# A change to a kernel

A Trainium2 kernel in raw Bass. Each change is traced through the code before it is run; then its result is given, and at the end why.

## The inputs

From the reference program:

~~~python
kernel_name = 'mk_adaln_d1_jaxref_r4_70e246'
_drawn_inputs = setup_inputs
def setup_inputs(seed: int=0):
    np.random.seed(seed)
    _w = jnp.asarray
    def _L0_attn_setup():
        import jax, jax.numpy as jnp
        import numpy as np
        N_HEADS = 16
        D_MODEL = 256
        SEQ_LEN = 512
        BATCH = 4
        key = jax.random.key(seed)
        k1, k2, k3 = jax.random.split(key, 3)
        std = 1.0 / np.sqrt(D_MODEL)
        x = jax.random.normal(k1, (BATCH, SEQ_LEN, D_MODEL), dtype=jnp.float32)
        w_qkv = std * jax.random.normal(k2, (D_MODEL, 3 * D_MODEL), dtype=jnp.float32)
        w_o = std * jax.random.normal(k3, (D_MODEL, D_MODEL), dtype=jnp.float32)
        return {'x': x, 'w_qkv': w_qkv, 'w_o': w_o}
    _L0_attn_in = _L0_attn_setup()
    def _L0_ffn_setup():
        import jax, jax.numpy as jnp
        import numpy as np
        N_EXPERTS = 8
        TOP_K = 2
        D_MODEL = 256
        HIDDEN = 1024
        ROUTED_H = 256
        BATCH, SEQ = (2, 1024)
        key = jax.random.key(seed)
        ks = jax.random.split(key, 8)
        std = 0.02
        return {'x': jax.random.normal(ks[0], (BATCH, SEQ, D_MODEL), dtype=jnp.float32), 'w12': std * jax.random.normal(ks[1], (N_EXPERTS, 2 * ROUTED_H, D_MODEL), dtype=jnp.float32), 'w3': std * jax.random.normal(ks[2], (N_EXPERTS, D_MODEL, ROUTED_H), dtype=jnp.float32), 'shared_w1': std * jax.random.normal(ks[3], (HIDDEN, D_MODEL), dtype=jnp.float32), 'shared_w2': std * jax.random.normal(ks[4], (HIDDEN, D_MODEL), dtype=jnp.float32), 'shared_w3': std * jax.random.normal(ks[5], (D_MODEL, HIDDEN), dtype=jnp.float32), 'router_w': std * jax.random.normal(ks[6], (N_EXPERTS, D_MODEL), dtype=jnp.float32), 'expert_bias': jnp.zeros((N_EXPERTS,), dtype=jnp.float32)}
    _L0_ffn_in = _L0_ffn_setup()
    _L0_c = _w((lambda *s: np.random.randn(*s).astype(np.float32) * 0.05)(8, 256))
    _L0_wmod = _w((lambda *s: np.random.randn(*s).astype(np.float32) * 0.05)(256, 6 * 256) * 256 ** (-0.5))
    _d = {'L0_attn_x': _L0_attn_in['x'], 'L0_attn_w_qkv': _L0_attn_in['w_qkv'], 'L0_attn_w_o': _L0_attn_in['w_o'], 'L0_ffn_w12': _L0_ffn_in['w12'], 'L0_ffn_w3': _L0_ffn_in['w3'], 'L0_ffn_shared_w1': _L0_ffn_in['shared_w1'], 'L0_ffn_shared_w2': _L0_ffn_in['shared_w2'], 'L0_ffn_shared_w3': _L0_ffn_in['shared_w3'], 'L0_ffn_router_w': _L0_ffn_in['router_w'], 'L0_ffn_expert_bias': _L0_ffn_in['expert_bias'], 'L0_c': _L0_c, 'L0_wmod': _L0_wmod}
    _x0 = _d['L0_attn_x']
    _d['L0_attn_x'] = jax.random.normal(jax.random.fold_in(jax.random.key(seed), 1), (8, 1024, 256), dtype=_x0.dtype)
    del _x0
    return _d
def setup_inputs(seed=0):
    import zlib
    import numpy as np
    out = dict(_drawn_inputs(seed))
    spreads = {'L0_ffn_expert_bias': (0.0, 0.8)}
    factors = {'L0_ffn_w12': 8.0,
     'L0_ffn_w3': 8.0,
     'L0_ffn_shared_w1': 6.794,
     'L0_ffn_shared_w2': 6.728,
     'L0_ffn_shared_w3': 6.709,
     'L0_ffn_router_w': 8.0}
    for name, (base, spread) in spreads.items():
        noise = np.random.default_rng([zlib.crc32(name.encode()), seed]).standard_normal(out[name].shape)
        drawn = base * np.exp(spread * noise) if base else spread * noise
        out[name] = jnp.asarray(drawn.astype(out[name].dtype))
    for name, factor in factors.items():
        out[name] = (out[name] * factor).astype(out[name].dtype)
    return out
~~~

## The kernel

This version passes the check below. Parts that the changes do not touch are left out, as marked.

~~~python
from contextlib import ExitStack
import concourse.bass as bass
from concourse import mybir
ALU = mybir.AluOpType
ACT = mybir.ActivationFunctionType
AX = mybir.AxisListType
F32 = mybir.dt.float32
U32 = mybir.dt.uint32
I32 = mybir.dt.int32
BF16 = mybir.dt.bfloat16
F16 = mybir.dt.float16
P = 128
B, T, D = 8, 1024, 256
NH, HD = 16, 16
NT, NF = T // P, D // P
GH = 4
NG = NH // GH
VW = HD + 1
NE, RH, SH = 8, 256, 1024
# ... lines 20 to 22 left out
NEG = -1e30
# ... lines 24 to 29 left out
ROW_HALF = 64
PAIRS = GH // 2
QC = 256
NQ = T // QC
UNIT = [(g, c, kt) for g in range(NG) for c in range(NQ) for kt in range(2 * c + 2)]
SLOTS = len(UNIT)
GROUP = SLOTS // NG
STEPS = NG * NQ
STEP_END = [max(t for t, (g, c, _) in enumerate(UNIT) if g * NQ + c == n) for n in range(STEPS)]
DIAGS = 2 * STEPS
RING = 8
# ... lines 41 to 58 stand in the diff
RT = ROWS // P
ROUND = (B - 1, 1)
LIST = tuple(n * T + ROWS for n in ROUND)
LISTS = (0, NE * LIST[0] + ROWS)
LIST_ROWS = LISTS[1] + NE * LIST[1] + ROWS
TILES = tuple((n * T * TOPK + NE * (ROWS - 1)) // ROWS for n in ROUND)
# ... lines 65 to 78 left out
TAIL = (
    (5, "ot", 0), (6, "ot", 1),
    (9, "op", 0), (10, "rest", 0), (11, "var", 0), (12, "norm2", 0, 0), (13, "norm2", 0, 1), (14, "halves", 0),
    (16, "ln", 0), (17, "low", 0), (18, "router", 0), (20, "route", 0), (22, "rank", 0), (24, "place", 0),
    (19, "up", 0), (21, "up", 1), (24, "up", 2), (26, "up", 3), (29, "up", 4), (31, "up", 5), (34, "up", 6), (36, "up", 7),
    (39, "down", 0), (42, "down", 1), (45, "down", 2), (48, "down", 3), (49, "store", 0),
    (43, "op", 1), (44, "rest", 1), (45, "var", 1), (46, "norm2", 1, 0), (47, "norm2", 1, 1), (48, "halves", 1),
    (51, "ln", 1), (52, "low", 1), (53, "router", 1), (55, "route", 1), (57, "rank", 1), (59, "place", 1),
    (54, "up", 8), (56, "up", 9), (59, "up", 10), (61, "up", 11), (63, "up", 12), (65, "up", 13), (68, "up", 14), (70, "up", 15),
    (73, "down", 4), (75, "down", 5),
    (8, "load_gb"), (8, "load_x", 1),
)
SPILL_AT = {1: [("down", -2)], 3: [("down", -1)], 4: [("store", -1)]}
HEAD_AT = {
    29: [("load_x1",)],
    33: [("spread1", 0)], 34: [("spread1", 1)], 35: [("norm1",)],
    38: [("turn", 0)], 40: [("turn", 1)],
    47: [("qk", 0)], 50: [("qk", 1)], 62: [("qk", 2)], 67: [("v", 0)], 71: [("v", 1)],
}
ALWAYS_AT = {8: [("qk", 3)], 51: [("load_x", 0)], 52: [("load_gates",)]}
# ... lines 99 to 101 left out
for t, kind, *at in TAIL:
    if kind == "up":
# ... lines 104 to 113 left out
END_FFN = [[("up", 0)]] + [[("hid", k - 1), ("up", k)] for k in range(1, 8)] + [[("hid", 7)]] + [[("down", k)] for k in range(4)]
END_FFN += [[("up", 8), ("store", 0)]] + [[("hid", k - 1), ("up", k)] for k in range(9, 16)] + [[("hid", 15)]] + [[("down", k)] for k in range(4, 8)]
END_FFN += [[("store", 1)]]
END_AT = [
    [("fetch", 4), ("fetch", 5), ("fetch", 6), ("fetch", 7)],
    [("down", -2)], [("ot", 0), ("ot", 1)], [("down", -1)], [("store", -1), ("load_gb",), ("load_x", 1)], [("op", 0), ("rest", 0)], [("begin",)],
    [("var", 0)], [("norm2", 0, 0)], [("norm2", 0, 1)], [("halves", 0), ("op", 1), ("rest", 1)], [("var", 1)], [("ln", 0), ("low", 0), ("norm2", 1, 0)],
    [("norm2", 1, 1)], [("router", 0), ("halves", 1)], [("route", 0)], [], [("ln", 1), ("low", 1)], [("rank", 0), ("place", 0)], [("router", 1), ("scatter", 0)],
# ... lines 122 to 124 left out
for n, items in enumerate(END_FFN):
# ... lines 126 to 140 left out
PARTS_OF = {"up": 6, "down": 3}
def tile_step(i):
    return [("xr", i + 2)] * (i + 2 < ALL_TILES) + [("tup", i + 1)] * (i + 1 < ALL_TILES) + [("ty", i)] + [("tlo", i + 1)] * (i + 1 < ALL_TILES)
def work(v):
    units, tail, spill, head = BODY[v]
    out = []
    for t in range(SLOTS if units else LAG + 2):
        if units:
            out.append(("scores", t))
        u = t - LAG
        if (units and u >= 0) or (tail and u < 0):
            out.append(("values", u))
# ... lines 153 to 189 left out
    if not units:
        begun = 0
        for n, items in enumerate(END_AT):
# ... lines 193 to 204 left out
        assert len(END_AT) - begun <= END_STEPS
    return out
BODY = {"first": (True, False, False, True), "second": (True, True, False, True), "loop": (True, True, True, True),
        "last": (True, True, True, False), "end": (False, True, True, False)}
WORK = {v: work(v) for v in BODY}
# ... lines 210 to 219 stand in the diff
LAST_USES.update({("xr", END_STEPS + 1): 0, ("tup", END_STEPS): 1, ("ty", END_STEPS - 1): 2})
def use_of(step):
    return step[:3] if step[0] == "max" else step[:2]
def buffers(v, was):
    now, free, owner, took, after = 0, [0] * BUFFERS, list(was), {}, {}
    closed = set(was)
    for kind, *at in WORK[v]:
        for of, reader in READER.items():
            if reader == kind and (of, at[0]) in took:
                free[took[(of, at[0])]] = now + READ[of]
                closed.add((of, at[0]))
        use = use_of((kind, *at))
        if kind in RINGED and use not in took:
            open_ = [i for i in range(BUFFERS) if owner[i] in closed]
            i = min(open_, key=lambda i: (max(free[i], now), free[i], i))
            if use in LAST_USES:
                i = LAST_USES[use]
                assert i in open_, use
            now = max(now, free[i])
# ... lines 239 to 245 stand in the diff
BEFORE = {"start": None, "first": "start", "second": "first", "loop": "second", "last": "loop", "end": "last"}
for v in BEFORE:
    USES[v], AFTER[v], LEFT[v] = buffers(v, LEFT[BEFORE[v]])
assert LEFT["loop"] == LEFT["second"]
DVE_SETUP = 30
DVE_FIRST = 33
# ... lines 252 to 258 stand in the diff
    list_dram = nc.dram_tensor("lists", [LIST_ROWS, RW // 2], F32).ap()
    ffn_parts = nc.dram_tensor("ffn_parts", [NE, P, 2 * UW], F16).ap()
    x_v = x.rearrange("b (t p) d -> b p t d", p=P)
    acc_v = acc_dram[0:B * T, :].rearrange("(b t p) d -> b p t d", b=B, p=P)
    spare_v = acc_dram[B * T:, :].rearrange("(r t p) d -> r p t d", r=2, p=P)
    with ExitStack() as ctx:
        def sb(name, shape, dt):
            return ctx.enter_context(nc.sbuf_tensor(name, shape, dt))
# ... lines 267 to 276 left out
        feat1 = sb("feat1", [P, NF, T], F32)
# ... lines 278 to 282 left out
        silu_h = sb("silu_h", [P, 2, 512], F32)
        o_raw = sb("o_raw", [P, 2, QC], F32)
        wqk_sb = sb("wqk_sb", [P, NG, NF, P], F32)
        wv_sb = sb("wv_sb", [P, NF, D], F32)
        wo_sb = sb("wo_sb", [P, NF, D], F32)
        rw_sb = sb("rw_sb", [P, 2, NF, NE], F16)
# ... lines 289 to 297 stand in the diff
        max_bf = sb("max_bf", [P, 2, SHIFT, PAIRS, NT], F16)
        l_inv = sb("l_inv", [P, 2, 2 * GH], F32)
        stats = sb("stats", [P, NT, 6], F32)
        mean_var = sb("mean_var", [P, NT, 2], F32)
        rstd = sb("rstd", [P, 3, NT], F32)
# ... lines 303 to 352 left out
        in_feat1 = feat1[:, :, :].rearrange("p f n -> p (f n)")
# ... lines 354 to 375 left out
        weights_in, pool_set, gates_stored = sem("weights_in"), sem("pool_set"), sem("gates_stored")
# ... lines 377 to 391 left out
        max_full, max_read, max_ready, max_turned = sem("max_full"), sem("max_read"), sem("max_ready"), sem("max_turned")
# ... lines 393 to 415 left out
        def apart(engine):
            engine.sem_inc(waits_apart, 1)
# ... lines 418 to 451 left out
        def _(sp):
# ... lines 453 to 463 left out
            def stack(hb, g):
                sp.wait_ge(part_low, at_group(hb, g))
                for i in range(len(Q_PART)):
                    for s in range(2):
                        to, of = slice(ROW_HALF * s + HD * i, ROW_HALF * s + HD * i + HD), HD * PAIRS * s
                        sp.dma_start(q_stack[to, g, :, :], parts[of:of + HD * PAIRS, g % 2, Q_PART[i], :]).then_inc(stacked[g], 16)
                        sp.dma_start(k_stack[to, g, :, :], parts[64 + of:64 + of + HD * PAIRS, g % 2, K_PART[i], :]).then_inc(stacked[g], 16)
# ... lines 471 to 494 left out
            def batch(b, v):
                f = b - 1
                units, tail, spill, head = BODY[v]
                for kind, *at in WORK[v]:
# ... lines 499 to 549 left out
                    elif kind == "load_x":
                        if at[0] == 1:
                            if spill:
                                sp.wait_ge(out_ready, at_down(f, -1))
                                apart(sp)
                            load_x(f, 1)
                        else:
                            if tail:
                                sp.wait_ge(out_ready, at_down(f, 3))
                                apart(sp)
                            load_x(b, 0)
                    elif kind == "load_gates":
                        if tail:
                            sp.wait_ge(norm2_ready, at_half(f, 1))
                            apart(sp)
                        load_gates(b)
                    elif kind == "load_gb":
                        if spill:
                            sp.wait_ge(out_scaled, at_down(f, -1))
                            apart(sp)
# ... lines 570 to 606 left out
        def _(pool):
            gp = nc.gpsimd
            gp.memset(ident[:, :], 0.0).then_inc(pool_set, 1)
            gp.memset(mask[:, :], 0.0).then_inc(pool_set, 1)
            gp.memset(v_sb[:, :, :], 1.0).then_inc(pool_set, 1)
            for e in range(NE):
                gp.memset(desc[:, e:e + 1], float(NE - e)).then_inc(pool_set, 1)
            gp.memset(tri[:, :], 1.0).then_inc(pool_set, 1)
            gp.memset(ones[:, :], 1.0).then_inc(pool_set, 1)
            gp.memset(carry[:, :], 0.0).then_inc(pool_set, 1)
            for r in range(2):
                for e in range(NE):
                    gp.memset(list_at[:, r, e:e + 1], float(LISTS[r] + e * LIST[r])).then_inc(pool_set, 1)
            gp.iota(tile_i[:, :], [[1, TILES[0]]], 0, 0).then_inc(pool_set, 1)
            gp.iota(ids[:, :, :].rearrange("p b t -> p (b t)"), [[P, B * NT]], 0, 1).then_inc(pool_set, 1)
            gp.iota(pad_ids[:, :, :].rearrange("p r t -> p (r t)"), [[P, 2 * RT]], B * T, 1).then_inc(pool_set, 1)
            gp.memset(hot_all[:, :, :], 0.0).then_inc(pool_set, 1)
            gp.memset(eps[:, :], EPS).then_inc(pool_set, 1)
            gp.memset(max_part[:, :, :, :], NEG).then_inc(pool_set, 1)
            pool.wait_ge(pool_set, 12 + 3 * NE)
            for b in range(B):
# ... lines 628 to 637 stand in the diff
                pool.wait_ge(exp_done, at_unit(b, t))
                apart(pool)
                p = probs[:, t % RING, :].rearrange("p (j n) -> p j n", j=GH)[:, :, lo:lo + P]
                gp.affine_select(p, p, [[0, GH], [1, P]], ALU.is_ge, 0.0, 0, -1).then_inc(masked, 1)
            def row_halves(f, h):
                pool.wait_ge(row_high, at_half(f, h))
                t = slice(4 * h, 4 * h + 4)
                gp.tensor_tensor(rows16[:, t, D:2 * D], norm[:, t, :], rows16[:, t, 0:D], ALU.subtract).then_inc(row_low, 1)
            def row_rest(f, h):
                pool.wait_ge(score_ready, at_half(f, h))
                apart(pool)
                t = slice(4 * h, 4 * h + 4)
                gp.tensor_scalar(row_scores[:, t, :], score[:, t, :], 1.0 / (W_SCALE * GB_SCALE), None, ALU.mult).then_inc(row_known, 1)
                gp.tensor_copy(rows16[:, t, HOT_AT:SCORE_AT], hot_all[:, bass.ds(f, 1), :].to_broadcast([P, 4, 2 * B])).then_inc(row_known, 1)
                gp.tensor_copy(row_ids[:, t, :], ids[:, bass.ds(f, 1), t].rearrange("p o t -> p t o")).then_inc(row_known, 1)
            def scatter(f, m):
                h = m // 4
                if m % 4 == 0:
                    pool.wait_ge(slots_ready, at_half(f, h))
                    apart(pool)
                    pool.wait_ge(row_known, f * 6 + (3 * h + 3))
                    apart(pool)
                    pool.wait_ge(row_low, at_half(f, h))
                    apart(pool)
                for n in range(2 * m, 2 * m + 2):
                    gp.indirect_dma_start(list_dram, bass.IndirectOffsetOnAxis(ap=slot_now[:, n % TOPK, n // TOPK:n // TOPK + 1], axis=0),
                                          rows32[:, n // TOPK, :], None).then_inc(listed_done, 16)
            def make_pads(r):
                if r == 1:
                    pool.wait_ge(listed_done, at_half(B - 2, 0) * LISTED)
                    gp.memset(pad_rows, 0.0).then_inc(pads_made, 1)
# ... lines 669 to 671 left out
                gp.tensor_copy(row_ids[:, 0:RT, :], pad_ids[:, r, :].unsqueeze(2)).then_inc(pads_made, 1)
            def add_tile(i):
# ... lines 674 to 678 left out
                for t in range(RT):
                    gp.indirect_dma_start(acc_dram, bass.IndirectOffsetOnAxis(ap=tile_id[i % 4][:, t:t + 1], axis=0),
                                          tile_out[i % 2][:, t, :], None, compute_op=ALU.add).then_inc(added[r], 16)
            def low(f, k):
                pool.wait_ge(hidden_high, at_up(f, k))
                gp.tensor_tensor(hidden[:, 1, k % 8, :], silu_h[:, k % 2, :], hidden[:, 0, k % 8, :], ALU.subtract).then_inc(hidden_low, 1)
            def add_rest(f, k):
                pool.wait_ge(out_scaled, at_down(f, k))
                gp.tensor_tensor(norm[:, k % NT, :], norm[:, k % NT, :], x_sb[:, k % NT, :], ALU.add).then_inc(out_ready, 1)
            def move_v(b):
                pool.wait_ge(values_done, at_unit(b, -1))
                apart(pool)
                pool.wait_ge(v_ready, at_half(b, 1))
                apart(pool)
                to = v_sb[:, :, (NH - GH) * VW:NH * VW].rearrange("p t (h d) -> p t h d", d=VW)[:, :, :, 0:HD]
                gp.tensor_copy(to, v_last[:, :, :].rearrange("p t (h d) -> p t h d", d=HD)).then_inc(v_moved, 1)
            def batch(b, v):
                f = b - 1
                units, tail, spill, head = BODY[v]
                for kind, *at in WORK[v]:
                    if kind == "scores" and is_diag(at[0]):
# ... lines 700 to 715 left out
                    elif kind == "down" and at[1] == PARTS_OF["down"] - 1:
                        add_rest(f, at[0])
            for _ in range(2):
# ... lines 719 to 728 left out
        def _(act):
# ... lines 730 to 732 left out
            act.wait_ge(pool_set, POOL_SET)
            def modulate(to, src, f, done):
                sc.activation(to, src, ACT.Identity, bias=mod_col[:, f:f + 1], scale=mod_col[:, 2 + f:3 + f]).then_inc(done, 1)
# ... lines 736 to 749 left out
            def part_hi(hb, v, g):
# ... lines 751 to 755 left out
                sc.activation(parts[:, g % 2, 0, :], buffer_of(v, ("qk", g))[:, :], ACT.Copy, scale=QK_SCALE).then_inc(part_high, 1)
# ... lines 757 to 767 left out
            def exps(b, v, t):
                _, c, kt = UNIT[t]
# ... lines 770 to 773 left out
                of = buffer_of(v, ("scores", t))[:, :].rearrange("p (j n) -> p j n", j=GH)
                to = probs[:, t % RING, :].rearrange("p (j n) -> p j n", j=GH)
                sc.activation(to[:, :, lo:QC], of[:, :, lo:QC], ACT.Exp, scale=SCALE / QK_SCALE ** 2).then_inc(exp_done, 1)
            def share(n):
# ... lines 778 to 781 left out
                sc.activation(to, stage[n % 2], ACT.Copy, scale=W_SCALE).then_inc(w_high, 1)
            def silu(f, v, k):
                act.wait_ge(hidden_low, at_up(f, k))
                act.wait_ge(up_full, at_up(f, k))
                of = buffer_of(v, ("up", k))[:, 0:512]
                if v == "end":
                    sc.activation(silu_h[:, k % 2, :], of, ACT.Silu, scale=1.0 / W_SCALE).then_inc(silu_ready, 1)
                else:
                    sc.activation(silu_h[:, k % 2, :], of, ACT.Tanh, scale=0.5 / W_SCALE).then_inc(silu_ready, 1)
            def hide(f, v, k):
# ... lines 792 to 799 left out
                sc.activation(hidden[:, 0, k % 8, :], silu_h[:, k % 2, :], ACT.Copy).then_inc(hidden_high, 1)
            def row_halves(f, v, h):
                if h == 0 or v in ("last", "end"):
                    act.wait_ge(head_turned, at_half(min(f + 1, B - 1), 1) if isinstance(f, int) else at_half(f + 1, 1))
# ... lines 804 to 812 left out
            def take_rows(i, of):
                act.wait_ge(tile_turned, at_tile(i))
                sc.activation(tile_feat[i % 2].rearrange("p a f n -> p (a f n)"), of[:, 0:4 * ROWS], ACT.Copy)
                sc.activation(tile_hot[i % 4], of[0:2 * B, 4 * ROWS:5 * ROWS], ACT.Copy).then_inc(tile_taken, 1)
            def tile_silu_of(i, of):
# ... lines 818 to 820 left out
                sc.activation(tile_silu[i % 2].rearrange("p (h n) -> p h n", h=2), of[:, :].rearrange("p (h m n) -> p h m n", h=2, m=2)[:, :, 0, :],
                              ACT.Silu, scale=1.0 / W_SCALE).then_inc(silu_done, 1)
# ... lines 823 to 833 left out
            def batch(b, v):
                f = b - 1
                units, tail, spill, head = BODY[v]
                for kind, *at in WORK[v]:
# ... lines 838 to 843 left out
                    elif kind == "ot":
                        act.wait_ge(ot_full, at_half(f, at[0]))
                        sc.activation(feat[:, at[0], :], buffer_of(v, ("ot", at[0]))[:, :], ACT.Copy).then_inc(ot_ready, 1)
# ... lines 847 to 851 left out
                    elif kind == "router":
                        h = at[0]
                        act.wait_ge(router_full, at_half(f, h))
                        sc.activation(score[:, 4 * h:4 * h + 4, :].rearrange("p t e -> p (t e)"), buffer_of(v, ("router", h))[:, 0:4 * NE],
                                      ACT.Sigmoid, scale=1.0 / W_SCALE).then_inc(score_ready, 1)
# ... lines 857 to 874 left out
                    elif kind == "qk":
# ... lines 876 to 900 left out
        def _(dve):
# ... lines 902 to 907 left out
            def spread(base, x_of, t0, t1, done):
# ... lines 909 to 912 left out
                apart(dve)
# ... lines 914 to 916 left out
            def norm1(hb, base):
# ... lines 918 to 921 left out
                for t in range(NT):
                    vec.tensor_scalar(rows[:, t, :], rows[:, t, :], rstd[:, 0, t:t + 1], rstd[:, 1, t:t + 1],
                                      ALU.mult, ALU.add).then_inc(norm1_ready, 1)
            def modulated(f, h, part, base):
                t0, t1 = 4 * h + 2 * part, 4 * h + 2 * part + 2
                if part == 0:
                    dve.wait_ge(std2_ready, at_half(f, h))
                    if not isinstance(f, int):
                        apart(dve)
# ... lines 931 to 938 left out
                for t in range(t0, t1):
                    last = vec.scalar_tensor_tensor(norm[:, t, :], norm[:, t, :], rstd[:, 0, t:t + 1], gates[:, 2, :], ALU.mult, ALU.add)
# ... lines 941 to 944 left out
            def split(hb, v, g):
                dve.wait_ge(part_high, at_group(hb, g))
                vec.scalar_tensor_tensor(parts[:, g % 2, 1, :], buffer_of(v, ("qk", g))[:, :], QK_SCALE, parts[:, g % 2, 0, :],
                                         ALU.mult, ALU.subtract).then_inc(part_low, 1)
            def take_v(hb, v, h):
# ... lines 950 to 952 left out
                of = buffer_of(v, ("v", h))[:, :].rearrange("p (t h d) -> p t h d", t=4, d=HD)
                n = NH - GH
                vec.tensor_copy(to[:, :, 0:n, :], of[:, :, 0:n, :])
                if v == "start":
                    vec.tensor_copy(to[:, :, n:, :], of[:, :, n:, :]).then_inc(v_ready, 1)
# ... lines 958 to 971 stand in the diff
                    dve.wait_ge(max_turned, at_group(b, g - 1))
                m = max_row[:, :, :, :].rearrange("p s i t -> p (s i t)")
                chain(vec.tensor_reduce(m, max_part[:, :, :, :].rearrange("p s i (t k) -> p (s i t) k", k=4), AX.X, ALU.max), base)
                parts_of = [max_bf[:, :, a, :, :] for a in range(SHIFT)]
                chain(vec.tensor_scalar(parts_of[0], max_row[:, :, :, :], -1.0 / SHIFT_UNIT, None, ALU.mult), base)
                vec.scalar_tensor_tensor(parts_of[1], max_row[:, :, :, :], -1.0 / SHIFT_UNIT, parts_of[0], ALU.mult, ALU.subtract).then_inc(max_ready, 1)
                dve.wait_ge(max_ready, at_group(b, g))
                if not isinstance(b, int):
                    apart(dve)
# ... lines 981 to 989 left out
            def hide(f, v, k, base):
                dve.wait_ge(silu_ready, at_up(f, k))
                of, s = buffer_of(v, ("up", k)), silu_h[:, k % 2, :]
                if v == "end":
                    vec.scalar_tensor_tensor(s, of[:, 512:1024], 1.0 / W_SCALE, s, ALU.mult, ALU.mult).then_inc(hidden_ready, 1)
                else:
                    chain(vec.scalar_tensor_tensor(s, s, 1.0, of[:, 0:512], ALU.add, ALU.mult), base)
                    vec.scalar_tensor_tensor(s, of[:, 512:1024], 0.5 / W_SCALE ** 2, s, ALU.mult, ALU.mult).then_inc(hidden_ready, 1)
            def take_down(f, v, k):
                if k == 0:
                    dve.wait_ge(gb_row_in, f * 16 + 16)
                    apart(dve)
                if k >= 0 and k % 4 == 0:
                    dve.wait_ge(row_low, at_half(f, k // 4))
                    apart(dve)
                dve.wait_ge(down_full, at_down(f, k + 1))
                vec.tensor_tensor(norm[:, k % NT, :], buffer_of(v, ("down", k))[:, 0:D], gates[:, 1, :], ALU.mult).then_inc(out_scaled, 1)
            def rest(f, v, h, base):
                dve.wait_ge(x_in[h], f * 16 + 16)
                apart(dve)
                if h == 0:
                    dve.wait_ge(gates_in, f * 32 + 32)
                    apart(dve)
                dve.wait_ge(part_done, at_half(f, h) * 16)
                apart(dve)
# ... lines 1015 to 1018 left out
                ins = vec.tensor_tensor(x_sb[:, 4 * h:4 * h + 4, :], x_sb[:, 4 * h:4 * h + 4, :], y, ALU.add)
                ins.then_inc(rest_ready, 1)
            def spread2(f, h, base):
                dve.wait_ge(rest_ready, at_half(f, h))
                apart(dve)
                spread(base, x_sb, 4 * h, 4 * h + 4, var2_ready)
            def feature_low(f, v, h):
                dve.wait_ge(ln_full, at_half(f, h))
                vec.tensor_copy(feat_parts[:, 1, :, 512 * h:512 * h + 512], buffer_b(v, ("ln", h))[:, 1024:2048].rearrange("p (f n) -> p f n", f=NF)).then_inc(feat_low, 1)
            def route(f, h, base):
# ... lines 1029 to 1033 left out
                chain(vec.tensor_tensor(some, score[:, t, :], bias_sb[:, :].unsqueeze(1).to_broadcast([P, 4, NE]), ALU.add), base)
                for r in range(2):
                    best = hot[:, r, t, :]
                    chain(vec.tensor_reduce(top, some, AX.X, ALU.max), base)
                    chain(vec.tensor_tensor(best, some, wide(top), ALU.is_equal), base)
                    chain(vec.tensor_tensor(best, best, desc[:, :].unsqueeze(1).to_broadcast([P, 4, NE]), ALU.mult), base)
                    chain(vec.tensor_reduce(top, best, AX.X, ALU.max), base)
                    chain(vec.tensor_tensor(best, best, wide(top), ALU.is_equal), base)
                    if r == 0:
                        chain(vec.scalar_tensor_tensor(some, best, NEG, some, ALU.mult, ALU.add), base)
                vec.tensor_tensor(chosen[:, t, :], hot[:, 0, t, :], hot[:, 1, t, :], ALU.add).then_inc(chosen_ready, 1)
            def place(f, v, h, base):
                dve.wait_ge(rank_full, at_half(f, h))
                t = slice(4 * h, 4 * h + 4)
                chain(vec.tensor_reduce(fresh[:, :], chosen[:, t, :].rearrange("p t e -> p e t"), AX.X, ALU.add), base)
                ins = vec.tensor_tensor(carry[:, :], carry[:, :], fresh[:, :], ALU.add)
# ... lines 1050 to 1052 left out
                chain(vec.tensor_tensor(slot[:, t, :], buffer_of(v, ("rank", h))[:, 0:4 * NE].rearrange("p (t e) -> p t e", e=NE),
                                        list_at[:, int(v == "end"), :].unsqueeze(1).to_broadcast([P, 4, NE]), ALU.add), base)
# ... lines 1055 to 1086 left out
            def know_tile(i):
# ... lines 1088 to 1091 left out
                vec.tensor_reduce(tile_gate[i % 4], tile_sel[i % 2], AX.X, ALU.add).then_inc(gate_ready, 1)
# ... lines 1093 to 1104 left out
            def out_tile(i, of):
# ... lines 1106 to 1109 left out
                vec.tensor_tensor(tile_out[i % 2].rearrange("p t d -> p (t d)"), of[:, 0:RT * D], tile_scale[i % 2], ALU.mult).then_inc(y_ready, 1)
# ... lines 1111 to 1179 left out
            for s in range(2):
                to = wqk_sb[:, :, :, :].rearrange("p g f (q s m) -> p (g f q) s m", q=2, s=2)[:, :, s, :]
                of = wqk_in.rearrange("p g f (q m s) -> p (g f q) m s", q=2, s=2)[:, :, :, s]
                vec.tensor_copy(to, of).then_inc(dve_step, 1)
# ... lines 1184 to 1186 left out
            dve.wait_ge(pool_set, POOL_SET)
# ... lines 1188 to 1208 left out
            vec.tensor_scalar(guard[:, 1, 1, :], mod_sb[:, 4 * D:5 * D], 1.0, None, ALU.add).then_inc(guard_ready, 1)
# ... lines 1210 to 1212 left out
            vec.tensor_scalar(mt[:, 0:2, :], ps[:, 0:2, :], 0.0, None, ALU.add).then_inc(dve_step, 1)
            count[0] += 1
            vec.tensor_scalar(mt[:, 2:4, :], ps[:, 2:4, :], 1.0, None, ALU.add).then_inc(setup_read, 1)
# ... lines 1216 to 1242 left out
        def _(pe):
            mm = nc.tensor.matmul
            s1 = [bank[2][:, 0:512], bank[2][:, 512:1024]]
            pe.wait_ge(c_ready, 1)
            pe.wait_ge(pool_set, POOL_SET)
            for k in range(3):
                if k >= 2:
                    pe.wait_ge(setup_read, k - 1)
                for f in range(NF):
                    last = mm(s1[k % 2][0:B, :], silu_c[:, f, :], wmod_sb[:, f, k * 512:(k + 1) * 512], start=(f == 0), stop=(f == NF - 1))
                last.then_inc(setup_full, 1)
            pe.wait_ge(setup_read, 3)
            for i, idx in enumerate((0, 1)):
                for f in range(NF):
                    k = 2 * i + f
                    last = nc.tensor.transpose(s1[1][:, k * B:(k + 1) * B], mod_sb[:, idx * D + f * P:idx * D + (f + 1) * P], ident[0:B, 0:B])
            last.then_inc(setup_full, 1)
            pe.wait_ge(setup_read, 4)
            def was_read(b, use):
                kind, *at = use
                if kind == "max_turn":
                    pe.wait_ge(rows_ready, at_group(b if at[0] else b + 1, at[0]))
                elif kind == "router":
# ... lines 1266 to 1276 left out
                elif kind == "scores":
                    pe.wait_ge(exp_done, at_unit(b, at[0]))
                elif kind == "max":
                    pe.wait_ge(max_read, at_max(b if at[0] else b + 1, *at))
                elif kind == "ot":
# ... lines 1282 to 1284 left out
                elif kind == "ln":
                    pe.wait_ge(feat_high, at_half(b - 1, at[0]))
                    pe.wait_ge(feat_low, at_half(b - 1, at[0]))
                elif kind == "up":
                    pe.wait_ge(hidden_ready, at_up(b - 1, at[0]))
                elif kind == "down":
                    pe.wait_ge(out_scaled, at_down(b - 1, at[0]))
                elif kind == "turn":
                    pe.wait_ge(feat1_ready, at_half(b + 1, at[0]))
                elif kind == "qk":
# ... lines 1295 to 1297 left out
            def take(b, v, use):
                was, here = AFTER[v][use]
                if was is not None:
                    was_read(b if here else b - 1, was)
                return buffer_of(v, use)
            def turn(to, src, f, ready, need, done):
                for t in range(NT):
                    pe.wait_ge(ready, need(t))
                    last = nc.tensor.transpose(to[:, t * P:(t + 1) * P], src[:, t, f * P:(f + 1) * P], ident[:, :])
                last.then_inc(done, 1)
            def turn1(b, v, i):
                turn(take(b, v, ("turn", i)), rows, i, norm1_ready, lambda t: (b + 1) * NT + (t + 1), head_turned)
            def qk(b, v, g):
                to = take(b, v, ("qk", g))
                pe.wait_ge(feat1_ready, at_half(b if g == NG - 1 else b + 1, 1))
                for c in range(2):
                    for f in range(NF):
                        last = mm(to[:, c * 512:(c + 1) * 512], wqk_sb[:, g, f, :], feat1[:, f, c * 512:(c + 1) * 512],
                                  start=(f == 0), stop=(f == NF - 1))
                last.then_inc(qk_full, 1)
            def make_v(b, v, h):
                to = take(b, v, ("v", h))
                for t in range(4):
                    for f in range(NF):
                        last = mm(to[:, t * D:(t + 1) * D], feat1[:, f, (4 * h + t) * P:(4 * h + t + 1) * P], wv_sb[:, f, :],
                                  start=(f == 0), stop=(f == NF - 1))
                last.then_inc(v_full, 1)
            def max_rows(b, v, g, p):
                of = b if v != "start" and g else b + 1
                if p == 0:
                    pe.wait_ge(stacked[g], of * STACK + STACK)
                to = take(b, v, ("max", g, p))
                pieces, i = MAX_CHUNKS[p % NCH][0], p // NCH
                for qt, k0, nk, at in pieces:
# ... lines 1332 to 1342 stand in the diff
                take(b, v, ("max_turn", g))
                to = buffer_b(v, ("max_turn", g))
                pe.wait_ge(max_ready, at_group(of, g))
                for qt in range(NT):
                    last = nc.tensor.transpose(to[0:SHIFT * GH, qt * P:(qt + 1) * P],
                                               max_bf[:, :, :, :, SEG[qt]].rearrange("p s a i -> p (s a i)"), ident_b[:, :])
                last.then_inc(max_turned, 1)
            def scores(b, v, t):
# ... lines 1351 to 1354 left out
                to = take(b, v, ("scores", t))
                for i in range(PAIRS):
                    for s in range(2):
                        r, at = slice(ROW_HALF * s, ROW_HALF * s + KS + SHIFT), QC * (2 * s + i)
                        last = mm(to[:, at + lo:at + QC], k_stack[r, g, i, kt * P:(kt + 1) * P],
                                  q_stack[r, g, i, QC * c + lo:QC * (c + 1)], start=True, stop=True)
                last.then_inc(att_full, 1)
            def values(b, u):
# ... lines 1363 to 1376 left out
                for j in range(GH):
                    h, at = (g * GH + j) * VW, QC * (2 * (j % 2) + j // 2)
                    last = mm(attended[n % 2][32 * j:32 * j + 32, lo:QC], v_sb[:, kt, h:h + 32],
                              probs[:, u % RING, at + lo:at + QC], start=(kt == 0), stop=(kt == 2 * c + 1))
                last.then_inc(values_done, 1)
            def turn_out(b, n):
                pe.wait_ge(raw_ready, at_step(b, n))
                for t in range(QC // P):
                    last = nc.tensor.transpose(attended[n % 2][:, QC + t * P:QC + (t + 1) * P], o_raw[:, n % 2, t * P:(t + 1) * P], ident[:, :])
                last.then_inc(out_turned, 1)
            def up(to, s, c, h, x, done):
                m, i = x // len(W_PART), x % len(W_PART)
                for f in range(NF):
                    last = mm(to[:, 512 * m:512 * m + 512], w_up[s][W_PART[i]][:, f, m * RH + h * P:m * RH + (h + 1) * P],
                              feat_parts[:, A_PART[i], f, c * 512:(c + 1) * 512],
                              start=(i == 0 and f == 0), stop=(i == len(W_PART) - 1 and f == NF - 1))
                if x == PARTS_OF["up"] - 1:
# ... lines 1394 to 1405 left out
            def tile_up(i, to):
                weights = expert_of(i)
                pe.wait_ge(tile_taken, at_tile(i))
                for h in range(2):
                    for m in range(2):
                        for x in range(len(W_PART)):
                            for f in range(NF):
                                last = mm(to[:, 512 * h + ROWS * m:512 * h + ROWS * (m + 1)],
# ... lines 1414 to 1418 left out
                for t in range(RT):
                    last = mm(pv[:, t * D:(t + 1) * D], tile_hot[i % 4][:, t * P:(t + 1) * P], gb16[:, :], start=True, stop=True)
# ... lines 1421 to 1431 left out
            def down(f, to, k, i):
# ... lines 1433 to 1438 left out
            def batch(b, v):
                f = b - 1
                units, tail, spill, head = BODY[v]
                for kind, *at in WORK[v]:
# ... lines 1443 to 1496 left out
                    elif kind == "count":
                        to = take(b, v, ("count", at[0]))
                        pe.wait_ge(carried, at_half(f, 1) + int(v == "end"))
                        mm(to[:, 0:NE], ones[:, :], carry[:, :], start=True, stop=True).then_inc(count_full, 1)
# ... lines 1501 to 1595 left out
~~~

## The check

Each version is built for the chip and then run in the instruction-level simulator with its race detector on. The run must end, and the outputs must be finite and agree with the reference within bounds. A version can fail by a data race, a semaphore race, a deadlock, NaN or inf, wrong values, a read of memory that it has not written, or a refusal by the build. The simulator fills memory that was never written with NaN and refuses most reads of bytes that still belong to an earlier tile.

## Change 1, to the kernel above

~~~diff
--- before.py
+++ after.py
@@ -41,18 +41,18 @@
 LAG = 4
 SEG = {0: 0, 2: 1, 1: 2, 5: 3, 6: 4, 4: 5, 3: 6, 7: 7}
 MAX_CHUNKS = (
-    (((3, 0, 512, 0),), 24, 1),
-    (((7, 0, 512, 0),), 28, 1),
-    (((7, 512, 512, 0),), 29, 1),
-    (((0, 0, 128, 0), (2, 0, 384, 128)), 3, 4),
-    (((1, 0, 256, 0), (5, 512, 256, 256)), 10, 4),
-    (((5, 0, 512, 0),), 14, 1),
-    (((6, 0, 512, 0),), 16, 1),
-    (((6, 512, 384, 0), (4, 512, 128, 384)), 17, 4),
-    (((4, 0, 512, 0),), 21, 1),
+    (((3, 0, 512, 0),), 24),
+    (((7, 0, 512, 0),), 28),
+    (((7, 512, 512, 0),), 29),
+    (((0, 0, 128, 0), (2, 0, 384, 128)), 3),
+    (((1, 0, 256, 0), (5, 512, 256, 256)), 10),
+    (((5, 0, 512, 0),), 14),
+    (((6, 0, 512, 0),), 16),
+    (((6, 512, 384, 0), (4, 512, 128, 384)), 17),
+    (((4, 0, 512, 0),), 21),
 )
 NCH = len(MAX_CHUNKS)
-MASKED = [i for i, (pieces, _, _) in enumerate(MAX_CHUNKS) if any(k0 + nk == (qt + 1) * P for qt, k0, nk, _ in pieces)]
+MASKED = [i for i, (pieces, _) in enumerate(MAX_CHUNKS) if any(k0 + nk == (qt + 1) * P for qt, k0, nk, _ in pieces)]
 MAXES = PAIRS * NCH
 TOPK = 2
 ROWS = 256
@@ -210,10 +210,11 @@
 WORK["start"] = [("turn", 0), ("turn", 1), ("qk", 0), ("qk", 1), ("qk", 2), ("v", 0), ("v", 1)]
 WORK["start"] += [("max", 0, p) for p in range(MAXES)] + [("max_turn", 0)]
 BUFFERS = 3
-BUSY = {"scores": 5, "values": 7, "max": 8, "up": 4, "down": 10, "op": 30, "ot": 17, "ln": 16, "router": 25, "turn": 17, "qk": 34, "v": 37,
+BUSY = {"scores": 5, "values": 7, "max": 6, "up": 4, "down": 10, "op": 30, "ot": 17, "ln": 16, "router": 25, "turn": 17, "qk": 34, "v": 37,
         "turn_out": 4, "max_turn": 8, "rank": 4, "count": 1, "xr": 11, "tup": 32, "ty": 15}
 READ = {"scores": 13, "max": 15, "up": 26, "down": 7, "op": 15, "ot": 12, "ln": 15, "router": 22, "turn": 14, "qk": 26, "v": 16,
         "max_turn": 14, "rank": 6, "count": 4, "xr": 18, "tup": 18, "ty": 9}
+READ_MASKED = 20
 READER = {"op": "rest", "ln": "low", "rank": "place", "count": "table"}
 RINGED = tuple(READ)
 LAST_USES = {("scores", SLOTS - BUFFERS + i): i for i in range(BUFFERS)}
@@ -239,7 +240,7 @@
             took[use], after[use], owner[i] = i, (owner[i], owner[i] in took), use
         now += BUSY.get(kind, 0)
         if kind in RINGED and kind not in READER and (kind not in PARTS_OF or at[1] == PARTS_OF[kind] - 1):
-            free[took[use]] = now + READ[kind]
+            free[took[use]] = now + (READ_MASKED if kind == "max" and at[1] % NCH in MASKED else READ[kind])
             closed.add(use)
     return took, after, tuple(owner)
 USES, AFTER, LEFT = {}, {}, {None: (None,) * BUFFERS}
@@ -252,7 +253,7 @@
 DVE_SECOND = 102
 DVE_LOOP = 102
 DVE_LAST = 113
-POOL_SET = 17 + 3 * NE + B
+POOL_SET = 16 + 3 * NE + B
 def adaln_layer(nc, x, w_qk, w_v, w_o, ffn_w, router_w, bias, c_t, w_mod, out):
     gates_dram = nc.dram_tensor("gates", [B, 4 * D], F32).ap()
     acc_dram = nc.dram_tensor("acc", [B * T + 2 * ROWS, D], F32).ap()
@@ -289,9 +290,8 @@
         ffn_sb = sb("ffn_sb", [P, NS, 2, UW], F16)
         shift_rows = sb("shift_rows", [SHIFT * GH, T], F16)
         gates = sb("gates_sb", [P, 4, D], F32)
-        mask = sb("mask", [P, P], BF16)
+        mask = sb("mask", [P, 512], BF16)
         ident = sb("ident", [P, P], F32)
-        ident_m = sb("ident_m", [P, P], BF16)
         ident_b = sb("ident_b", [P, P], F16)
         max_part = sb("max_part", [P, 2, PAIRS, 4 * NT], F32)
         max_row = sb("max_row", [P, 2, PAIRS, NT], F32)
@@ -628,10 +628,9 @@
                 gp.memset(hot_all[:, b, :].rearrange("p (r k) -> p r k", r=2)[:, :, b], 1.0).then_inc(pool_set, 1)
             gp.affine_select(tri[:, :], tri[:, :], [[1, P]], ALU.is_ge, 0.0, -1, -1).then_inc(pool_set, 1)
             gp.affine_select(ident[:, :], ident[:, :], [[-1, P]], ALU.not_equal, 1.0, 0, 1).then_inc(pool_set, 1)
-            gp.affine_select(mask[:, :], mask[:, :], [[-1, P]], ALU.is_ge, NEG, 0, 1).then_inc(pool_set, 1)
+            gp.affine_select(mask[:, 512 - P:], mask[:, 512 - P:], [[-1, P]], ALU.is_ge, NEG, 0, 1).then_inc(pool_set, 1)
             pool.wait_ge(pool_set, 15 + 3 * NE + B)
             gp.tensor_copy(ident_b[:, :], ident[:, :]).then_inc(pool_set, 1)
-            gp.tensor_copy(ident_m[:, :], ident[:, :]).then_inc(pool_set, 1)
             def select(b, t):
                 _, c, kt = UNIT[t]
                 lo = P * (kt - 2 * c)
@@ -958,14 +957,21 @@
                 else:
                     vec.tensor_copy(v_last[:, t, :].rearrange("p t (h d) -> p t h d", d=HD), of[:, :, n:, :]).then_inc(v_ready, 1)
             def maxima(b, v, g, p):
-                pieces, col, parts_ = MAX_CHUNKS[p % NCH]
+                pieces, col = MAX_CHUNKS[p % NCH]
                 i = p // NCH
                 dve.wait_ge(max_full, at_max(b, g, p))
                 of = buffer_of(v, ("max", g, p))[:, :].rearrange("p (s n) -> p s n", s=2)
-                if parts_ == 1:
+                if p % NCH not in MASKED:
                     vec.tensor_reduce(max_part[:, :, i, col:col + 1].rearrange("p s n -> p (s n)"), of, AX.X, ALU.max).then_inc(max_read, 1)
-                else:
-                    vec.tensor_reduce(max_part[:, :, i, col:col + 4], of.rearrange("p s (k n) -> p s k n", k=4), AX.X, ALU.max).then_inc(max_read, 1)
+                    return
+                if not isinstance(b, int):
+                    apart(dve)
+                for _, _, nk, at in pieces:
+                    for s in range(2):
+                        scored, to = of[:, s, at:at + nk], col + at // P
+                        last = vec.tensor_tensor_reduce(scored, scored, mask[:, 512 - nk:], scale=1.0, scalar=NEG, op0=ALU.add, op1=ALU.max,
+                                                        accum_out=max_part[:, s, i, to:to + 1])
+                last.then_inc(max_read, 1)
             def shifts(b, g, base):
                 dve.wait_ge(max_read, at_max(b, g, MAXES - 1))
                 if past(at_group(b, g - 1)):
@@ -1332,11 +1338,7 @@
                     for s in range(2):
                         r = slice(ROW_HALF * s, ROW_HALF * s + KS)
                         last = mm(to[:, 512 * s + at:512 * s + at + nk], q_stack[r, g, i, qt * P:(qt + 1) * P], k_stack[r, g, i, k0:k0 + nk],
-                                  start=True, stop=k0 + nk < (qt + 1) * P)
-                    if k0 + nk == (qt + 1) * P:
-                        for s in range(2):
-                            x = 512 * s + at + nk - P
-                            last = mm(to[:, x:x + P], ident_m[:, :], mask[:, :], start=False, stop=True)
+                                  start=True, stop=True)
                 last.then_inc(max_full, 1)
             def max_turn(b, v, g):
                 of = b if v != "start" and g else b + 1
~~~

### Trace

1. The diff, hunk by hunk.
 - `MAX_CHUNKS` drops its third field; `MASKED` unpacks two.
 - `BUSY["max"]` goes from 8 to 6, and `READ_MASKED = 20` is used in `buffers`, so PSUM buffer assignment can change.
 - `POOL_SET` goes from 17 to 16 + 3*NE + B.
 - `mask` becomes [P, 512] BF16; `ident_m` goes.
 - The Pool `affine_select` works on `mask[:, 512 - P:]`; the copy into `ident_m` goes.
 - `maxima` uses `tensor_tensor_reduce` per piece and per s on masked chunks, writing PSUM in place and `max_part` through `accum_out`, with an added `apart`.
 - `max_rows` loses its mask matmuls; every matmul is `start=True, stop=True`.

2. The Pool counter. Before the first wait: ident, mask, v_sb (3), desc (8), tri, ones, carry (3), list_at (16), three iotas (3), hot_all, eps, max_part (3). That is 36 = 12 + 3*8, matching `pool.wait_ge(pool_set, 12 + 3 * NE)`. Then 8 memsets and 3 selects give 47 = 15 + 24 + 8, the second wait. One copy remains: 48 = 16 + 24 + 8 = `POOL_SET`. The visible waits by ACT, DVE and PE are met exactly at the last increment, so none hangs and none passes early.

3. Is all of `mask` written before VectorE reads it? `gp.memset(mask[:, :], 0.0)` covers all 512 columns, the select rewrites 384..511 after the first wait, and `dve.wait_ge(pool_set, POOL_SET)` stands in the DVE setup. Value 48 needs every Pool increment, the select's included. The read of bytes 0..1023 per partition is ordered.

4. Mask content. Pattern [[-1, P]], base 0, channel multiplier 1 with `is_ge` keeps 0 where p - x >= 0 and puts NEG where x > p, with x counted from column 384. For a piece of nk columns, `mask[:, 512 - nk:]` has nk columns, the last 128 triangular. nk = 128 gives the triangle alone; nk = 384 gives 256 zeros and the triangle; nk = 512 the whole. Shapes agree with `of[:, s, at:at + nk]`.

5. Does the triangle belong on every piece of every masked chunk? `MASKED` uses `any`, while the new loop masks all pieces. Chunk 0: 512 = 4*128, yes. Chunk 1: 512 against 1024, no. Chunk 2: 1024, yes. Chunk 3: 128 = 1*128 and 384 = 3*128, both. Chunk 4: 256 = 2*128 and 768 = 6*128, both. Chunk 5: 512 against 768, no. Chunk 6: 512 against 896, no. Chunk 7: 896 = 7*128 and 640 = 5*128, both. Chunk 8: 512 against 640, no. So `MASKED` is [0, 2, 3, 4, 7] and no piece is masked wrongly.

6. Destination columns, `col + at // P`, against `shifts`, which takes groups of four columns per SEG entry. Chunk 0: 24, group 6, SEG[3] = 6. Chunk 2: 29, group 7, SEG[7]. Chunk 3: 3 (group 0, SEG[0]) and 4 (group 1, SEG[2]). Chunk 4: 10 (group 2, SEG[1]) and 12 (group 3, SEG[5]). Chunk 7: 17 (group 4, SEG[6]) and 20 (group 5, SEG[4]). Unmasked: 28, 14, 16, 21 in groups 7, 3, 4, 5, for qt 7, 5, 6, 4. No two collide.

7. The old form wrote four columns per mixed chunk; columns such as 5, 6, 11, 13, 18 and 19 are now untouched. Could they hold NaN or stale maxima? The Pool memset fills all of `max_part` with NEG, and within the printed lines only `maxima` writes it later, always to the same columns. They stay at NEG and leave the max unchanged.

8. Is the operand mix legal? One tensor input is in PSUM and the other is SBUF bf16; the Trainium skill's PSUM page allows at most one PSUM input on VectorE and asks 4-byte writes there. The buffer feeds exponentials in an fp32 view, and `scored` comes through the same plain view as the matmul accumulators, so the written word is fp32. All operands start at partition 0, so the quadrant rule on two SBUF inputs is not met. Output equals input exactly, element on element, and a PSUM operand rules out the two-port mode that harms shifted overlaps. The Trainium skill does not give this instruction's argument list; `scalar=NEG` as the seed and max as the reducing operation give max(NEG, scores + mask), the wanted value.

9. Same-engine order. A chunk with two pieces issues four instructions and only the last increments `max_read`. VectorE is strict FIFO according to the PSUM page, but the vector page warns that a read after a write on that engine needs a semaphore. Who reads these writes? `shifts` waits `max_read` at p = 17 before its `tensor_reduce`; that is a later FIFO instruction's completion, after the p = 16 masked ones. The four writes are disjoint columns and disjoint PSUM ranges, so nothing inside the run depends on another. `shifts` itself is chained before the next group's writes.

10. PE reuse of the PSUM buffer. The in-place write adds a VectorE write to banks that were only read. `was_read` for "max" waits `max_read` at the same use; one increment per chunk remains, on the last instruction of either branch. FIFO completion covers the other three writes. The next matmul has `start=True`, so VectorE's leftovers are overwritten.

11. `max_rows`. `last` is always the s = 1 matmul of the last piece. Chunk 3 writes columns 0..127 and 128..511 of each bank, both with `start=True`: the second clears only has_written bits, not data, and with the mask matmuls removed nothing accumulates. No wait left with them; PE keeps its `pool_set` wait.

12. The buffer plan. `at[1]` for ("max", g, p) is p, so the new expression is right. The assignment is simulated statically and `AFTER` is recomputed from it, so waits follow the new owners. Whether `LAST_USES` and `LEFT["loop"] == LEFT["second"]` still assert clean depends on the omitted lines of `work`; it cannot be counted here. Owners must be closed before being retaken, which holds ordering whatever the times are.

13. `apart(dve)` follows the wait only for a register b, as in `shifts`. `DVE_*` counts are of chained steps; the new instructions do not increment `dve_step`. SBUF grows by 768 - 256 = 512 bytes per partition; the total cannot be formed.

14. Weighing. No fault followed from the printed lines. The riskiest access is the in-place PSUM write with `accum_out`, closed by `last.then_inc(max_read, 1)` with the PE wait in `was_read`. What remains open is a build refusal from the planning asserts or the instruction's form. A pass is expected.

Verdict before the run: it passes the check (chance of passing: 77 in 100).

### Result

The version passed the check.

## Why change 1 passed

A near version failed with a data race:

~~~text
RaceCondition: Single-core race (core 0)
WRITE(max_part) without proper synchronization with prior op WRITE(max_part) which is DVE instruction #60, but this WRITE is only synchronized with DVE instructions through #57.
Prior Instruction I-6958 : DVE TENSOR_TENSOR_REDUCE_ADD_MAX wait:S[max_full]>=3 out=[dt.float32@silu_h_set:[[1024, 128], [1, 512]], dt.float32@max_part_set+29:[[128, 128], [1, 1]]] in=[dt.float32@bank0_set:[[1024, 128], [1, 512]], dt.float32@feat1_set:[[2048, 128], [1, 512]], -1000000000000000000000000000000, 1] isa_opcode=174 verify=True op_name=TENSOR_TENSOR_REDUCE_ADD_MAX rd1_en=True subdim=0 shape=CustomDveShape.TTSS imm2=0.0 row=1 perf_max=0 stateful=False 
[cut]
~~~

From that version to this one (the hunks that bear on the fault; 6 others are left out):

~~~diff
--- before.py
+++ after.py
@@ -42,16 +42,16 @@
 SEG = {0: 0, 2: 1, 1: 2, 5: 3, 6: 4, 4: 5, 3: 6, 7: 7}
 MAX_CHUNKS = (
-    (((3, 0, 512, 0),), 24, 1),
-    (((7, 0, 512, 0),), 28, 1),
-    (((7, 512, 512, 0),), 29, 1),
-    (((0, 0, 128, 0), (2, 0, 384, 128)), 3, 4),
-    (((1, 0, 256, 0), (5, 512, 256, 256)), 10, 4),
-    (((5, 0, 512, 0),), 14, 1),
-    (((6, 0, 512, 0),), 16, 1),
-    (((6, 512, 384, 0), (4, 512, 128, 384)), 17, 4),
-    (((4, 0, 512, 0),), 21, 1),
+    (((3, 0, 512, 0),), 24),
+    (((7, 0, 512, 0),), 28),
+    (((7, 512, 512, 0),), 29),
+    (((0, 0, 128, 0), (2, 0, 384, 128)), 3),
+    (((1, 0, 256, 0), (5, 512, 256, 256)), 10),
+    (((5, 0, 512, 0),), 14),
+    (((6, 0, 512, 0),), 16),
+    (((6, 512, 384, 0), (4, 512, 128, 384)), 17),
+    (((4, 0, 512, 0),), 21),
 )
 NCH = len(MAX_CHUNKS)
-MASKED = [i for i, (pieces, _, _) in enumerate(MAX_CHUNKS) if any(k0 + nk == (qt + 1) * P for qt, k0, nk, _ in pieces)]
+MASKED = [i for i, (pieces, _) in enumerate(MAX_CHUNKS) if any(k0 + nk == (qt + 1) * P for qt, k0, nk, _ in pieces)]
 MAXES = PAIRS * NCH
 TOPK = 2
@@ -959,14 +958,19 @@
                     vec.tensor_copy(v_last[:, t, :].rearrange("p t (h d) -> p t h d", d=HD), of[:, :, n:, :]).then_inc(v_ready, 1)
             def maxima(b, v, g, p):
-                pieces, col, parts_ = MAX_CHUNKS[p % NCH]
+                pieces, col = MAX_CHUNKS[p % NCH]
                 i = p // NCH
                 dve.wait_ge(max_full, at_max(b, g, p))
                 of = buffer_of(v, ("max", g, p))[:, :].rearrange("p (s n) -> p s n", s=2)
-                if p % NCH == 2:
-                    vec.tensor_tensor_reduce(out=silu_h[:, 0, 0:512], in0=of[:, 0, :], in1=feat1[:,0,0:512], scale=1.0, scalar=NEG, op0=ALU.add, op1=ALU.max, accum_out=max_part[:, 0, i, col:col + 1])
-                if parts_ == 1:
+                if p % NCH not in MASKED:
                     vec.tensor_reduce(max_part[:, :, i, col:col + 1].rearrange("p s n -> p (s n)"), of, AX.X, ALU.max).then_inc(max_read, 1)
-                else:
-                    vec.tensor_reduce(max_part[:, :, i, col:col + 4], of.rearrange("p s (k n) -> p s k n", k=4), AX.X, ALU.max).then_inc(max_read, 1)
+                    return
+                if not isinstance(b, int):
+                    apart(dve)
+                for _, _, nk, at in pieces:
+                    for s in range(2):
+                        scored, to = of[:, s, at:at + nk], col + at // P
+                        last = vec.tensor_tensor_reduce(scored, scored, mask[:, 512 - nk:], scale=1.0, scalar=NEG, op0=ALU.add, op1=ALU.max,
+                                                        accum_out=max_part[:, s, i, to:to + 1])
+                last.then_inc(max_read, 1)
             def shifts(b, g, base):
                 dve.wait_ge(max_read, at_max(b, g, MAXES - 1))
~~~

The easiest break was two unordered VectorE writes to one `max_part` column. In the near version, chunk 2 ran a `tensor_tensor_reduce` with `accum_out=max_part[:, 0, i, col:col + 1]`, carrying no increment. Its third field is 1, so `if parts_ == 1:` then ran `tensor_reduce` into `max_part[:, :, i, col:col + 1]`. Column 29 was written twice with no wait between.

The message names the first write: `TENSOR_TENSOR_REDUCE_ADD_MAX`, `wait:S[max_full]>=3`, output `max_part_set+29`, which is chunk 2 at p = 2. The later WRITE is synchronized only through #57, short of #60; it is likely that `tensor_reduce`, as the cut message does not name it.

The message sets the deciding rule: issue order on VectorE does not order two overlapping writes. The vector page gives a neighbouring rule for read-after-write.

The passing version makes the paths exclusive: `if p % NCH not in MASKED:` ends in `return`, and a masked chunk writes `max_part` only through `accum_out`. Its column is `col + at // P`, its half `s`, its pair `i`, so chunk 2 writes column 29 once for each `s` and `i`. The next group's writes follow `dve.wait_ge(max_read, at_max(b, g, MAXES - 1))` in `shifts`. The in-place score ranges are disjoint by `at` and `s`.

The trace in hindsight. The forecast was right. Step 9 decided it with step 6: the writes within a chunk go to disjoint columns and PSUM ranges, and `shifts` waits on `max_read` before the next group overwrites them. Step 6's columns recount as 24, 28, 29, 3, 4, 10, 12, 14, 16, 17, 20 and 21, all different. Step 2's 36, 47 and 48 also recount.

Step 12 left the planning asserts open because lines of `work` are left out, and step 8 left the instruction's argument form open; the pass settles both for the build and the simulator. Step 8 took the score buffer as fp32 from its uses; the near message prints `bank0_set` as float32. A chip was not run.

To carry over. When a reduction gains a new instruction with an `accum_out` column, check that no other unwaited VectorE instruction writes that column in the same trip, and that the branches choosing between them are exclusive.
